# A change to a kernel

A Trainium2 kernel in Tile. Each change is traced through the code before it is run; then its result is given, and at the end why.

## The inputs

The reference program's inputs, by name, type and shape:

~~~text
x: float32 [64, 32, 256]
ctx_512: float32 [64, 257, 64]
L0_xattn_Wq: float32 [256, 256]
L0_xattn_Wkv_expand: float32 [512, 64]
L0_xattn_Wout: float32 [256, 256]
L0_attn_g_norm: float32 [256]
L0_attn_Wq: float32 [256, 2048]
L0_attn_Wkv: float32 [256, 256]
L0_attn_Wout: float32 [2048, 256]
L0_attn_g_out: float32 [256]
L0_ffn_Wr: float32 [16, 256]
L0_ffn_br: float32 [16]
L0_ffn_W1: float32 [1024, 256]
L0_ffn_W2: float32 [256, 1024]
L1_xattn_Wq: float32 [2048, 256]
L1_xattn_w_kc_q: float32 [16, 128, 192]
L1_xattn_w_kc_kv: float32 [16, 128, 64]
L1_xattn_W_qr: float32 [16, 192, 64]
L1_xattn_W_kr: float32 [16, 64, 64]
L1_xattn_Wo: float32 [256, 2048]
L1_attn_Wq: float32 [16, 256, 16]
L1_attn_bq: float32 [16, 16]
L1_attn_Wk: float32 [4, 256, 16]
L1_attn_bk: float32 [4, 16]
L1_attn_Wv: float32 [4, 256, 16]
L1_attn_bv: float32 [4, 16]
L1_ffn_router_w: float32 [256, 8]
L1_ffn_gate_w: float32 [8, 256, 512]
L1_ffn_up_w: float32 [8, 256, 512]
L1_ffn_down_w: float32 [8, 512, 256]
~~~

## The kernel

This version passes the check below. Parts that the changes do not touch are left out, as marked.

~~~python
from contextlib import ExitStack
import concourse.bass as bass
import concourse.tile as tile
from concourse import mybir
from concourse._compat import with_exitstack
F32 = mybir.dt.float32
AF = mybir.ActivationFunctionType
ALU = mybir.AluOpType
AX = mybir.AxisListType
PSUM = bass.MemoryType.PSUM
P = 128
B, S, D = 64, 32, 256
NT = B * S // P
NG = NT // 4
KC = D // P
NKV, DC = 257, 64
NH = 16
# ... lines 18 to 20 left out
DP = D + 4
# ... lines 22 to 27 left out
V_GOUT, V_BR, V_BV, V_GN, V_BQ, V_BK = 0, 256, 272, 336, 338, 340
V_N = 342
def bc(ap, axis, n):
    shape = list(ap.shape)
    shape.insert(axis, n)
    return ap.unsqueeze(axis).to_broadcast(shape)
@with_exitstack
def perceiver_kernel(ctx: ExitStack, tc: tile.TileContext, a: dict, out: bass.AP):
    nc = tc.nc
    const = ctx.enter_context(tc.tile_pool(name="const", bufs=1))
    xtp = ctx.enter_context(tc.tile_pool(name="xtp", bufs=2))
    xnp = ctx.enter_context(tc.tile_pool(name="xnp", bufs=4))
# ... lines 40 to 49 left out
        return pool.tile(shape, F32, name=name)
    def sm(name, shape):
        return small.tile(shape, F32, tag=name.split("_")[0], name=name)
    cst = const.tile([P, C_N], F32, name="cst")
    xf = [const.tile([P, DP], F32, tag=f"x{t}", name=f"x{t}") for t in range(NT)]
    xs = [x[:, :D] for x in xf]
# ... lines 56 to 67 left out
    for o in range(KC):
        nc.sync.dma_start(
            a_kv[0:DC, o * P : (o + 1) * P].rearrange("p (r z) -> p r z", r=4),
# ... lines 71 to 74 left out
    def load_ctxa(g):
        src_ = a["ctxa"].rearrange("d (t c) -> d t c", c=P)[:, 4 * g : 4 * g + 4, :]
        nc.sync.dma_start(ctxa[0:DC, 4 * g : 4 * g + 4, :], src_)
        nc.sync.dma_start(ctxa[DC:P, 4 * g : 4 * g + 4, 0:64], src_[:, :, 64:P])
# ... lines 79 to 81 left out
    vec = const.tile([P, V_N], F32, name="vec")
    nc.sync.dma_start(vec, a["vecs"])
    for t in range(4, NT):
        nc.sync.dma_start(xs[t], a["x"][t * P : (t + 1) * P, :])
    for g in range(1, NG):
# ... lines 87 to 91 left out
    m4 = cst[:, C_M4 : C_M4 + 4]
    caus = cst[:, C_CAUS : C_CAUS + S]
    desc = cst[:, C_DESC : C_DESC + 16]
    pad = const.tile([P, DP], F32, name="pad")
    nc.vector.memset(pad, 0.0)
    nc.vector.memset(pad[:, D : D + 1], 2.0 * B * S)
    srt = dram.tile([NR, DP], F32, name="srt")
# ... lines 99 to 106 left out
    def rstd_of(mv, n, name, power=False):
        if power:
            rs = sm(f"lnr_{name}", [P, n])
            nc.gpsimd.tensor_scalar(rs, mv[:, :, 1], EPS, None, ALU.add)
            nc.gpsimd.tensor_tensor(rs, rs, mhalf[:, 0:n], ALU.pow)
            return rs
        ve = sm(f"lnv_{name}", [P, n])
        nc.vector.tensor_scalar_add(ve, mv[:, :, 1], EPS)
        sd = sm(f"lns_{name}", [P, n])
        nc.scalar.activation(sd, ve, AF.Sqrt)
        rs = sm(f"lnr_{name}", [P, n])
        nc.vector.reciprocal(rs, sd)
        return rs
    def stats(mv_slot, src, name):
# ... lines 121 to 159 stand in the diff
            tp = ps.tile([P, 512], F32, tag="mm", name=f"tp_{name}{g}_{k}")
            for i in range(4):
                nc.tensor.transpose(
                    tp[:, i * P : (i + 1) * P], xn[i][:, k * P : (k + 1) * P], ident
                )
            if gain is None:
                nc.scalar.copy(xT[:, k, :], tp)
            else:
                nc.scalar.activation(xT[:, k, :], tp, AF.Copy, scale=gain[:, k : k + 1])
        return xT
    def transposed_part(xn, xT, ps, k, name):
        tp = ps.tile([P, 512], F32, tag="mm", name=f"tp_{name}_{k}")
        for i in range(4):
            nc.tensor.transpose(tp[:, i * P : (i + 1) * P], xn[i][:, k * P : (k + 1) * P], ident)
        nc.scalar.copy(xT[:, k, :], tp)
    def softmax_rows(s_ps, t, work, name):
        s = work.tile([P, NH, S], F32, tag="s", name=f"s_{name}{t}")
        nc.vector.scalar_tensor_tensor(
            s.rearrange("p (r h) k -> p r (h k)", r=4),
            s_ps[:, :, :P],
            0.25,
            bc(caus4, 1, 4),
            ALU.mult,
            ALU.add,
        )
# ... lines 185 to 196 stand in the diff
        for c in range(4):
            nc.tensor.transpose(pt[:, c * P : (c + 1) * P], sf[:, c * P : (c + 1) * P], ident)
        pT = work.tile([P, 4, P], F32, tag="pT", name=f"pT_{name}{t}")
        nc.scalar.copy(pT.rearrange("p c q -> p (c q)"), pt)
        return pT
    mask2 = const.tile([P, 2], F32, name="mask2")
    nc.vector.tensor_reduce(
        mask2, m8.rearrange("p (r w) -> p w r", r=4), AX.X, ALU.add
    )
    caus4 = const.tile([P, P], F32, name="caus4")
    nc.vector.tensor_copy(caus4.rearrange("p (h k) -> p h k", h=4), bc(caus, 1, 4))
    def by_pairs(dst, src_):
        for k in range(KC):
            for o in range(KC):
                nc.sync.dma_start(
# ... lines 212 to 219 stand in the diff
                    rs = slice(32 * r, 32 * r + 32)
# ... lines 221 to 227 stand in the diff
                    )
        return s_ps
    gn = vec[:, V_GN : V_GN + KC]
    latT = {}
    keys = {}
    mbw = ExitStack()
    mbp = mbw.enter_context(tc.tile_pool(name="mbp", bufs=8))
    wb0 = ExitStack()
    kvp = wb0.enter_context(tc.tile_pool(name="wB0", bufs=2))
    def keys_norm(g):
        latT[g] = ln_group(g, "b", twice=True, act=True, power=g == 0)
    def keys_turn(g, ps):
        latT[g] = transposed(latT[g], ps, g, "b", gain=gn)
    def keys_of(g, ps, part):
        xT = latT[g]
        if part == 0:
            keys[g] = kvp.tile([P, 4, D], F32, tag="kv", name=f"kvb{g}"), sm(f"ssk_b{g}", [P, 4])
        kv, ssk = keys[g]
        for i in range(2 * part, 2 * part + 2):
            kv_ps = ps.tile([P, D], F32, tag="mm", name=f"kvp{g}_{i}")
# ... lines 248 to 255 left out
            nc.scalar.copy(kv[:, i, :], kv_ps)
            junk = kvp.tile([P, P], F32, tag="junk", name=f"junkb{g}_{i}")
            nc.scalar.activation(junk, kv[:, i, :P], AF.Square, accum_out=ssk[:, i : i + 1])
        if part == 1:
            sk = sm(f"sk_b{g}", [P, 4])
            nc.scalar.activation(sk, ssk, AF.Sqrt, bias=keps, scale=1.0 / 16.0)
            rk = sm(f"rk_b{g}", [P, 4])
            nc.vector.reciprocal(rk, sk)
# ... lines 264 to 266 left out
    def turn_keys(g, ps):
        kv = keys[g]
        kT_ps = ps.tile([P, 512], F32, tag="mm", name=f"kTp{g}")
        for i in range(4):
            nc.tensor.transpose(kT_ps[:, i * P : (i + 1) * P], kv[:, i, :P], ident)
        kT = kvp.tile([P, 512], F32, tag="kT", name=f"kTb{g}")
        nc.vector.tensor_copy(kT, kT_ps)
        keys[g] = kT, kv
    with tc.tile_pool(name="wA", bufs=2) as work, tc.tile_pool(
# ... lines 276 to 282 stand in the diff
        nc.sync.dma_start(b_kv, a["b_wkv"].rearrange("(k p) o -> p k o", p=P))
        b_o = weight(wabp, "b_o", [P, NH, D])
        nc.sync.dma_start(b_o, a["b_wo"].rearrange("(h p) o -> p h o", p=P))
        c_1 = weight(wcp, "c_1", [P, KC, 1024])
        nc.sync.dma_start(c_1, a["c_w1T"].rearrange("(k p) o -> p k o", p=P))
# ... lines 288 to 291 left out
        feats, sc, vals, turned, ctxo = {}, {}, {}, {}, {}
        def group(g, part):
            if g >= NG:
                return
            if g not in feats:
                qT = work.tile([P, KC, 512], F32, tag="qT", name=f"qTa{g}")
# ... lines 298 to 304 stand in the diff
                if part == 1:
                    q_ps = ps2.tile([P, 512], F32, tag="mm", name=f"qa{g}_{o}")
                    for k in range(KC):
                        nc.tensor.matmul(
                            q_ps, a_q[:, k, osl], xT[:, k, :], start=(k == 0), stop=(k == KC - 1)
                        )
                    nc.scalar.copy(qT[:, o, :], q_ps)
                if part == 2:
                    k_ps = ps2.tile([P, 512], F32, tag="mm", name=f"ka{g}_{o}")
                    nc.tensor.matmul(
                        k_ps,
                        a_kv[0:DC, osl],
                        ctxa[0:DC, 4 * g : 4 * g + 4, :],
# ... lines 318 to 320 left out
                    for w in range(2):
                        nc.scalar.activation(
                            kd[:, o, :, w, :],
                            k_ps.rearrange("p (b k) -> p b k", b=16),
                            AF.Copy,
                            scale=mask2[:, w : w + 1],
                        )
# ... lines 328 to 336 stand in the diff
            v_ps = [ps2.tile([P, 512], F32, tag="mm", name=f"va{t}_{z}") for z in range(2)]
            for jj in range(2):
                for z in range(2):
                    zs = slice(64 * z, 64 * z + 64)
                    for r in range(4):
                        nc.tensor.matmul(
                            v_ps[z][32 * r : 32 * r + 32, jj * D : (jj + 1) * D],
                            ctxa[zs, t, jj * S : (jj + 1) * S],
                            a_kv[zs, D : 2 * D],
                            start=True,
                            stop=True,
                            tile_position=(64 * z, 32 * r),
                        )
            for z in range(2):
                for jj in range(2):
                    nc.vector.tensor_tensor(
                        vd[:, 2 * z + jj],
                        v_ps[z][:, jj * D : (jj + 1) * D].rearrange(
                            "p (c h d) -> p c h d", c=4, h=4
                        ),
                        bc(bc(m4, 2, 16), 1, 4),
                        ALU.mult,
                    )
        def gather(t):
            pT, vd = turned.pop(t), vals.pop(t)
            o_ps = ps1.tile([P, KC, P], F32, tag="o", name=f"oa{t}")
            for j in range(4):
                for c in range(4):
                    p0 = 64 * (c % 2)
                    nc.tensor.matmul(
                        o_ps[p0 : p0 + 64, c // 2, j * S : (j + 1) * S],
                        vd[:, j, c].rearrange("p h d -> p (h d)"),
                        pT[:, c, j * S : (j + 1) * S],
                        start=True,
                        stop=True,
                    )
            oT = ctxo[t] = work.tile([P, KC, P], F32, tag="oT", name=f"oTa{t}")
            nc.scalar.copy(oT, o_ps)
        def project(t):
            oT = ctxo.pop(t)
            y_ps = ps1.tile([P, D], F32, tag="o", name=f"ya{t}")
            for k in range(KC):
                nc.tensor.matmul(
                    y_ps, oT[:, k, :], a_o[:, k, :], start=(k == 0), stop=(k == KC - 1)
                )
            nc.vector.tensor_add(xs[t], xs[t], y_ps)
# ... lines 383 to 392 stand in the diff
            12: [lambda: keys_of(0, ps2, 0)],
            13: [lambda: keys_of(0, ps2, 1)],
            15: [lambda: turn_keys(0, ps2)],
        }
        for t in range(NT + 2):
            if t + 1 < NT:
                score(t + 1)
            if t > 1:
                project(t - 2)
# ... lines 402 to 411 stand in the diff
    maskd = [dram.tile([16, 512], F32, name=f"maskd{g}") for g in range(NG)]
    choice = {}
    def choose_norm(g, act=True):
        choice[g] = ln_group(g, "r", act=act)
    def choose_turn(g, ps, work):
        xn = choice[g]
        xT = choice[g] = work.tile([P, KC, 512], F32, tag="xTr", name=f"xTr{g}", bufs=1)
        for k in range(KC):
            tp = ps.tile([P, 512], F32, tag="mm", name=f"tpr{g}_{k}")
            for i in range(4):
                nc.tensor.transpose(
                    tp[:, i * P : (i + 1) * P], xn[i][:, k * P : (k + 1) * P], ident
                )
            nc.scalar.copy(xT[:, k, :], tp)
        return xT
    def choose_blocks(g, ps, work):
        xT = choice[g]
        lg = work.tile([P, 4, 16], F32, tag="lg", name=f"lgc{g}", bufs=1)
        l_ps = ps.tile([P, 4, 16], F32, tag="mm", name=f"lpc{g}")
# ... lines 431 to 439 left out
        nc.vector.tensor_tensor(lg, l_ps, bc(vec[:, V_BR : V_BR + 16], 1, 4), ALU.add)
        mx = sm(f"mxc_{g}", [P, 4])
        nc.vector.tensor_reduce(mx, lg, AX.X, ALU.max)
        nc.vector.tensor_tensor(lg, lg, bc(mx, 2, 16), ALU.subtract)
        nc.scalar.activation(lg, lg, AF.Exp)
        su = sm(f"suc_{g}", [P, 4])
        nc.vector.tensor_reduce(su, lg, AX.X, ALU.add)
        ri = sm(f"ric_{g}", [P, 4])
        nc.vector.reciprocal(ri, su)
        nc.vector.tensor_tensor(lg, lg, bc(ri, 2, 16), ALU.mult)
        mask = work.tile([P, 4, 16], F32, tag="mask", name=f"maskc{g}", bufs=1)
        choice[g] = lg, mx, mask
    def choose_best(g, work, rounds):
        lg, mx, mask = choice[g]
        for r in rounds:
            nc.vector.tensor_reduce(mx, lg, AX.X, ALU.max)
            eq = work.tile([P, 4, 16], F32, tag="eq", name=f"eqc{g}_{r}", bufs=1)
            nc.vector.tensor_tensor(eq, lg, bc(mx, 2, 16), ALU.is_equal)
            nc.vector.tensor_tensor(eq, eq, bc(desc, 1, 4), ALU.mult)
            m2 = sm(f"m2c_{g}_{r}", [P, 4])
            nc.vector.tensor_reduce(m2, eq, AX.X, ALU.max)
# ... lines 461 to 470 left out
        mT_ps = ps.tile([16, 512], F32, tag="mm", name=f"mTp{g}")
# ... lines 472 to 476 left out
    def spread_to(mb, g, f):
        src = maskd[g].rearrange("(f z) t -> z f t", z=2)
# ... lines 479 to 524 left out
    def fetch(t, work):
        ct = work.tile([P, 2, NKV], F32, tag="rct", name=f"rct{t}", bufs=1)
        rt = work.tile([P, 2, NKV], F32, tag="rrt", name=f"rrt{t}", bufs=1)
        for z in range(2):
            src = a["ctxT"][:, 4 * t + 2 * z : 4 * t + 2 * z + 2, :]
# ... lines 530 to 553 left out
    with tc.tile_pool(name="wB", bufs=2) as work, tc.tile_pool(
        name="psB", bufs=1, space=PSUM
    ) as ps1, tc.tile_pool(name="psB2", bufs=2, space=PSUM) as ps2, tc.manual_schedule(
        engines={
# ... lines 558 to 562 left out
    ):
# ... lines 564 to 585 left out
        def query_part(n_):
# ... lines 587 to 590 left out
                queries[pair] = work.tile([P, NH, 256], F32, tag="qT", name=f"qTb{pair}")
            qT = queries[pair]
            xT = latT[pair // 2]
            c0 = 256 * (pair % 2)
            q_ps = ps2.tile([P, 2, 256], F32, tag="mm", name=f"qb{pair}_{h2}")
# ... lines 596 to 616 left out
        def similar(t):
            g, i = divmod(t, 4)
            kT = keys[g][0]
            qT, q2 = queries[t // 2], squares.pop(t)
            s_ps = ps1.tile([P, 512], F32, tag="S", name=f"Sb{t}")
# ... lines 622 to 642 left out
        def scale(t):
            s_ps, rq = sims[t]
            nc.vector.reciprocal(rq, rq)
            pT = sims[t] = work.tile([P, 512], F32, tag="pT", name=f"pTb{t}")
            nc.vector.tensor_tensor(pT, s_ps, rq, ALU.mult)
        def power(t):
            nc.scalar.activation(sims[t], sims[t], AF.Exp)
        def share(t):
            pT = sims[t]
            den = ps1.tile([P, 512], F32, tag="W", name=f"denb{t}", bufs=4)
            nc.tensor.matmul(den, blk, pT, start=True, stop=True)
            rd = work.tile([P, 512], F32, tag="rq", name=f"rdb{t}")
            nc.vector.reciprocal(rd, den)
            nc.vector.tensor_tensor(pT, pT, rd, ALU.mult)
        def gather(t):
            g, i = divmod(t, 4)
            kv, pT = keys[g][1], sims.pop(t)
            oT = ctxo[t] = work.tile([P, NH, P], F32, tag="oT", name=f"oTb{t}", bufs=1)
            av = [ps1.tile([P, 512], F32, tag="W", name=f"avb{t}_{j}", bufs=4) for j in range(4)]
            for j in range(4):
                jsl = slice(j * S, (j + 1) * S)
                nc.tensor.matmul(av[j], kv[jsl, i, P:], pT[jsl, :], start=True, stop=True)
            for j in range(4):
                jsl = slice(j * S, (j + 1) * S)
                avr = av[j].rearrange("p (h q) -> p h q", h=NH)
                if j % 2 == 0:
                    nc.vector.tensor_copy(oT[:, :, jsl], avr)
                else:
                    nc.scalar.copy(oT[:, :, jsl], avr)
# ... lines 672 to 678 left out
        def norm_stats(t):
            mv = sm(f"lnm_bo{t}", [P, 1, 2])
            stats(mv[:, 0, :], outs[t], f"bo{t}")
            ve = sm(f"lnv_bo{t}", [P, 1])
# ... lines 683 to 686 left out
        def norm_out(t):
            y_ps, mv, sd = outs.pop(t)
            rs = sm(f"lnr_bo{t}", [P, 1])
# ... lines 690 to 697 left out
        for n_ in range(AHEAD):
# ... lines 699 to 701 left out
        steps = {}
# ... lines 703 to 731 left out
        def spread(g):
            mb = []
            for f in range(8):
                mb.append(mbp.tile([P, 512], F32, tag="mb", name=f"mb{g}_{f}"))
# ... lines 736 to 795 left out
    with tc.tile_pool(name="wC", bufs=2) as work, tc.tile_pool(
        name="psC", bufs=2, space=PSUM
    ) as ps2, tc.manual_schedule(
        engines={mybir.EngineType.PE, mybir.EngineType.Activation}
    ):
# ... lines 801 to 920 left out
        xT = xT_c1
        rot0 = d_context(
            0, w1.tile([P, 4, NKV], F32, name="ct_d0"), w1.tile([P, 4, 2, DC], F32, name="na_d0")
        )
        for g in range(1, NG):
            hs = []
            for f in range(8):
                hs.append(work.tile([P, 512], F32, tag="h", name=f"hc{g}_{f}", bufs=9))
                hidden(g, f, xT, mb[f], hs[f], ps2, "h")()
            if g == 1:
                mb = spread(2)
                xn = ln_group(2, "c", power=True)
# ... lines 933 to 935 left out
            if g == 3:
                xn = ln_group(0, "d", power=True)
# ... lines 938 to 943 left out
            for i in range(4):
                output(g, hs, i, ps2, "y")
                if (g, i) == (1, 1):
                    xT = transposed(xn, ps2, 2, "c")
# ... lines 948 to 952 left out
                if g == 3 and i == 0:
                    latT[0] = transposed(xn, ps2, 0, "d")
# ... lines 955 to 964 left out
    with mbw, wd1:
# ... lines 966 to 968 left out
        with tc.tile_pool(name="wD", bufs=2) as work, tc.tile_pool(
            name="psD", bufs=1, space=PSUM
        ) as ps1, tc.tile_pool(
            name="psD2", bufs=2, space=PSUM
        ) as ps2, tc.manual_schedule(engines={mybir.EngineType.PE}):
# ... lines 974 to 987 stand in the diff
                        q_ps,
                        (e_q if part == 1 else e_k)[:, k, o * P : (o + 1) * P],
                        xT[:, k, :],
                        start=(k == 0),
                        stop=(k == KC - 1),
                    )
                if part == 1:
                    nc.scalar.activation(
                        qT[:, o, :], q_ps, AF.Identity, bias=e_b[:, 0, o : o + 1]
                    )
                else:
                    for w in range(2):
                        nc.scalar.activation(
                            kd[:, o, :, w, :],
                            q_ps.rearrange("p (b k) -> p b k", b=16),
                            AF.Identity,
                            scale=mask2[:, w : w + 1],
                            bias=e_bk[:, o, w : w + 1],
# ... lines 1006 to 1017 left out
            nc.vector.tensor_reduce(of4, ident.rearrange("p (z k) -> p z k", k=4), AX.X, ALU.add)
            nc.vector.tensor_reduce(
                maskj, of4.rearrange("p (r j) -> p j r", r=4)[:, 0:4], AX.X, ALU.add
# ... lines 1021 to 1025 left out
            def last_part(t, o_ps):
                for r in range(4):
                    rs = slice(32 * r, 32 * r + 32)
                    nc.tensor.matmul(
                        o_ps[rs, 1, 0:S],
                        plast[t % 3][rs, :],
                        ident[rs, rs],
# ... lines 1033 to 1049 left out
                    queries[gh] = work.tile([P, 8, 8, S], F32, tag="qT", name=f"qTd{gh}")
                d_queries(gh, r2, ps1, "mm")
            def score(b):
                ct = rot[b // 4][0]
                qT = queries[b // 8]
                probs[b] = pb = work.tile([P, 2, 2, NKV], F32, tag="pp", name=f"pp{b}", bufs=3)
                for u in range(2):
                    s_ps = ps2.tile([P, 2, 512], F32, tag="S", name=f"Sd{b}_{u}")
# ... lines 1058 to 1070 left out
                    for hh in range(2):
                        nc.scalar.activation(
# ... lines 1073 to 1075 left out
                            bias=nm[:, hh : hh + 1],
# ... lines 1077 to 1088 left out
            def turn(b):
                pT = work.tile([P, 2, 512], F32, tag="pT", name=f"pTd{b}")
                for c in range(2):
# ... lines 1092 to 1101 left out
                    else:
                        nc.vector.tensor_copy(pT[:, c, :], pt)
                o_ps = ps1.tile([P, 2, 256], F32, tag="o", name=f"od{b}")
                if b % 4 == 0 and b > 0:
                    last_part(b // 4 - 1, o_ps)
                del probs[b]
                probsT[b] = pT, o_ps
            def gather(b):
                t, j = divmod(b, 4)
                if j == 0:
                    ctxo[t] = work.tile([P, 8, P], F32, tag="co", name=f"co{t}")
                na, (pT, o_ps) = rot[t][1], probsT.pop(b)
                for c in range(2):
                    for hh in range(2):
                        nc.tensor.matmul(
                            o_ps[64 * hh : 64 * hh + 64, 0, :],
                            na[:, j, c, :],
                            pT[:, c, hh * 256 : (hh + 1) * 256],
                            start=(c == 0),
                            stop=(c == 1),
                        )
                nc.vector.tensor_copy(
                    ctxo[t][:, :, j * S : (j + 1) * S],
                    o_ps[:, 0, :].rearrange("p (r q) -> p r q", r=8),
                )
            def project(t):
                co = ctxo.pop(t)
                y_ps = ps1.tile([P, D], F32, tag="mm", name=f"yd{t}")
# ... lines 1130 to 1133 left out
                nc.tensor.matmul(
                    y_ps,
                    lastT.pop(t).rearrange("p j q -> p (j q)"),
# ... lines 1137 to 1140 left out
                nc.vector.tensor_add(xs[t], xs[t], y_ps)
# ... lines 1142 to 1145 left out
            steps, lat = {}, {}
            for g in range(1, NG):
                b0 = 16 * (g - 1)
                steps[b0 + 1] = lambda g=g: lat.update({g: ln_group(g, "d", power=g == 3)})
                def half(k, g=g):
                    if k == 0:
                        latT[g] = xtp.tile([P, KC, 512], F32, tag="xT", name=f"xT_d{g}")
                    transposed_part(lat[g], latT[g], ps1, k, f"d{g}")
# ... lines 1154 to 1162 stand in the diff
                    else e_features(0, z // KC, z % KC, ps1)
                )
            for b in range(NB + 2):
                if b % 4 == 1 and b // 4 + 2 < NT:
                    rotated(b // 4 + 2)
# ... lines 1168 to 1173 left out
                if 1 <= b <= NB:
                    gather(b - 1)
                if b % 4 == 3 or b == NB - 2:
                    r0 = b // 4 * NE * P if b % 4 == 3 else NE * B * S
                    nc.sync.dma_start(
                        srt[r0 : r0 + NE * P].rearrange("(j p) c -> p j c", p=P), bc(pad, 1, NE)
                    )
                if b in steps:
                    steps[b]()
# ... lines 1183 to 1188 left out
                elif b == NB:
                    last_part(NT - 1, ps1.tile([P, 2, 256], F32, tag="o", name="odl"))
                if b == 40:
                    nc.gpsimd.tensor_tensor(e_bk, bc(e_b[:, 1], 2, 2), bc(mask2, 1, KC), ALU.mult)
                if b == 16:
# ... lines 1194 to 1196 left out
                    for k in range(KC):
                        for z in range(4):
                            o, w = divmod(z, 2)
# ... lines 1200 to 1208 left out
                    for z, v0 in enumerate((V_BQ, V_BK)):
# ... lines 1210 to 1217 left out
                    e_v = wep.tile([P, KC, DC], F32, name="e_v")
# ... lines 1219 to 1223 left out
    for e in range(NE):
        for n_, (key, k_) in enumerate((("f_wg", KC), ("f_wu", KC), ("f_wd", 4))):
            nc.sync.dma_start(
                fw[:, e * FE + n_ * 1024 : e * FE + n_ * 1024 + 1024].rearrange(
# ... lines 1228 to 1248 left out
    cum = w1.tile([P, NT + 1, NE], F32, name="cum")
    nc.vector.memset(cum[:, 0, :], 0.0)
    slots = w1.tile([P, NT], mybir.dt.uint32, name="slots")
    for t in range(NT):
        nc.gpsimd.tensor_copy(xf[t][:, D : D + 1], token[:, t : t + 1])
# ... lines 1254 to 1263 stand in the diff
            if part == 0:
                e_group_start(g)
                for k in range(KC):
                    transposed_part(lat.pop(g) if k else lat[g], feats[g][2], ps2, k, f"e{g}")
# ... lines 1268 to 1343 stand in the diff
            for k in range(KC):
                tp = ps2.tile([P, 512], F32, tag="mm", name=f"tpf{ts[0]}_{k}")
                for i in range(len(ts)):
                    nc.tensor.transpose(
                        tp[:, i * P : (i + 1) * P], xn[i][:, k * P : (k + 1) * P], ident
                    )
                nc.scalar.copy(xT[:, k, : len(ts) * P], tp[:, : len(ts) * P])
        def route(ts):
            n_, t0 = len(ts), ts[0]
            xT = rows.pop(ts)
            l_ps = ps2.tile([P, n_, NE], F32, tag="mm", name=f"lpf{t0}")
            for i in range(n_):
# ... lines 1356 to 1363 left out
            rt = sm(f"rtf_{t0}", [P, n_, NE])
            nc.scalar.activation(rt, l_ps, AF.Exp, scale=-1.0)
            nc.vector.tensor_scalar_add(rt, rt, 1.0)
            nc.vector.reciprocal(rt, rt)
            mx = sm(f"mxf_{t0}", [P, n_])
            nc.vector.tensor_reduce(mx, rt, AX.X, ALU.max)
            nc.vector.tensor_tensor(rt, rt, bc(mx, 2, NE), ALU.is_equal)
            nc.vector.tensor_tensor(rt, rt, bc(desc[:, 0:NE], 1, n_), ALU.mult)
            m2 = sm(f"m2f_{t0}", [P, n_])
            nc.vector.tensor_reduce(m2, rt, AX.X, ALU.max)
            nc.vector.tensor_tensor(
                oh[:, t0 : t0 + n_, :], rt, bc(m2, 2, NE), ALU.is_equal
            )
            for i, t in enumerate(ts):
                nc.vector.tensor_add(cum[:, t + 1, :], cum[:, t, :], oh[:, t, :])
                nc.gpsimd.tensor_copy(xf[t][:, D + 1 : D + 2], mx[:, i : i + 1])
        def send(ts):
            n_ = len(ts)
            gs = slice(ts[0], ts[0] + n_)
            rank = ps2.tile([P, n_ * NE], F32, tag="mm", name=f"rank{ts[0]}")
# ... lines 1384 to 1389 left out
            sl = sm(f"slr_{ts[0]}", [P, n_, NE])
            nc.vector.tensor_tensor(
                sl, rank.rearrange("p (t e) -> p t e", e=NE), bc(base, 1, n_), ALU.add
            )
            nc.vector.tensor_tensor(sl, sl, oh[:, gs, :], ALU.mult)
            slf = sm(f"slf_{ts[0]}", [P, n_])
            nc.vector.tensor_reduce(slf, sl, AX.X, ALU.add)
            nc.vector.tensor_copy(slots[:, gs], slf)
            for t in ts:
                d = nc.gpsimd.indirect_dma_start(
                    out=srt,
                    out_offset=bass.IndirectOffsetOnAxis(ap=slots[:, t : t + 1], axis=0),
                    in_=xf[t],
                    in_offset=None,
                ).ins
                for e in sent:
                    tc.declare_no_dep(d, e.name, reason="rows of different tokens")
                sent.append(d)
        def count():
            cnt = ps2.tile([P, NE], F32, tag="mm", name="cnt")
            nc.tensor.matmul(cnt, one, cum[:, NT, :], start=True, stop=True)
            n_t = w1.tile([P, NE, NT], F32, name="n_t")
            nc.vector.tensor_tensor(n_t, bc(cnt, 2, NT), bc(n128, 1, NE), ALU.is_gt)
            tiles = w1.tile([P, NE], F32, name="tiles")
            nc.vector.tensor_reduce(tiles, n_t, AX.X, ALU.add)
            nc.vector.tensor_scalar_mul(tiles, tiles, float(P))
            last = w1.tile([P, NE], F32, name="last")
            nc.vector.tensor_tensor_scan(last, one[:, 0:NE], tiles, 0.0, ALU.mult, ALU.add)
            L = NE - 1
            te = w1.tile([P, NS, L], F32, name="te")
            nc.vector.tensor_tensor(te, bc(ntile, 2, L), bc(last[:, 0:L], 1, NS), ALU.is_ge)
            tef = w1.tile([P, NS], F32, name="tef")
            nc.vector.tensor_reduce(tef, te, AX.X, ALU.add)
            nc.vector.tensor_tensor(te, te, bc(tiles[:, 0:L], 1, NS), ALU.mult)
            row = w1.tile([P, NS], F32, name="row")
            nc.vector.tensor_reduce(row, te, AX.X, ALU.add)
            nc.vector.tensor_sub(row, ntile, row)
            nc.vector.scalar_tensor_tensor(row, tef, float(B * S), row, ALU.mult, ALU.add)
# ... lines 1428 to 1434 left out
        for g in range(3):
            for z, step in enumerate((route_norm, route_turn, route, send)):
                routing[4 * g + 5 + z] = [(step, tuple(range(4 * g, 4 * g + 4)))]
        most, rest = (12, 13, 14), (15,)
        routing[15].append((route_norm, most))
        routing[16] += [(route_turn, most), (route_norm, rest)]
# ... lines 1441 to 1461 stand in the diff
    we0.close()
    with tc.tile_pool(name="wF", bufs=2) as work:
        landed = mybir.DependencyInfo(mybir.DependencyClass.Sync, mybir.DependencyReason.DATA)
        with tc.tile_pool(name="psF", bufs=2, space=PSUM) as ps2, tc.manual_schedule(
            engines={mybir.EngineType.PE}
        ):
            def fetch_rows(j):
                r = work.tile([P, DP], F32, tag="r", name=f"r{j}", bufs=4)
                row = nc.sync.value_load(rowi[0:1, j : j + 1], min_val=0, max_val=NR - P)
                ld = nc.sync.dma_start(r, srt[bass.ds(row, P), :]).ins
                for d in sent:
                    tc.add_manual_dep(ld, d.name, landed, reason="rows of any token")
                xn = work.tile([P, D], F32, tag="xn", name=f"xns{j}")
                nc.vector.tensor_scalar(
                    xn, r[:, :D], r[:, D + 2 : D + 3], r[:, D + 3 : D + 4], ALU.mult, ALU.add
# ... lines 1477 to 1480 left out
                for k in range(KC):
                    nc.tensor.transpose(tp[:, k, :], xn[:, k * P : (k + 1) * P], ident)
                xT = work.tile([P, KC, P], F32, tag="xTs", name=f"xTs{j}")
                nc.scalar.copy(xT, tp)
# ... lines 1485 to 1527 left out
            for j in range(NS + 1):
# ... lines 1529 to 1543 left out
                if j > 0:
                    r, ti, _ = rows_of.pop(j - 1)
# ... lines 1546 to 1630 left out
~~~

## The check

Each version is built for the chip and then run in the instruction-level simulator with its race detector on. The run must end, and the outputs must be finite and agree with the reference within bounds. A version can fail by a data race, a semaphore race, a deadlock, NaN or inf, wrong values, a read of memory that it has not written, or a refusal by the build. The simulator fills memory that was never written with NaN and refuses most reads of bytes that still belong to an earlier tile. Tile gives a tile its slot at its first write; tiles of one tag take their slots in the order in which the code first writes them, while other ready work may be reordered; a deadlock over slots is found when the kernel is built.

## Change 1, to the kernel above

~~~diff
--- before.py
+++ after.py
@@ -121,39 +121,40 @@
         st = sm(f"lnb_{name}", [P, 6])
         nc.vector.bn_stats(st, src)
         nc.vector.bn_aggr(mv_slot, st)
+    def ln_scale(mv, name, twice=False, power=False):
+        rs = rstd_of(mv, 4, name, power)
+        if twice:
+            v2 = sm(f"lnw_{name}", [P, 4, 2])
+            nc.vector.tensor_tensor(v2[:, :, 1], mv[:, :, 1], rs, ALU.mult)
+            nc.vector.tensor_tensor(v2[:, :, 1], v2[:, :, 1], rs, ALU.mult)
+            rs2 = rstd_of(v2, 4, f"{name}b", power)
+            nc.vector.tensor_tensor(rs2, rs2, rs, ALU.mult)
+            rs = rs2
+        sh = sm(f"lnh_{name}", [P, 4])
+        nc.vector.scalar_tensor_tensor(sh, mv[:, :, 0], -1.0, rs, ALU.mult, ALU.mult)
+        return rs, sh
+    def ln_out(x_, rs, sh, i, name, act=False):
+        y = xnp.tile([P, D], F32, tag="xn", name=f"xn_{name}_{i}")
+        if act:
+            nc.scalar.activation(
+                y, x_, AF.Identity, scale=rs[:, i : i + 1], bias=sh[:, i : i + 1]
+            )
+        else:
+            nc.vector.scalar_tensor_tensor(
+                y,
+                x_,
+                rs[:, i : i + 1],
+                sh[:, i : i + 1].to_broadcast([P, D]),
+                ALU.mult,
+                ALU.add,
+            )
+        return y
     def ln_group(g, name, twice=False, act=False, power=False):
         mv = sm(f"lnm_{name}{g}", [P, 4, 2])
         for i in range(4):
             stats(mv[:, i, :], xs[4 * g + i], f"{name}{g}_{i}")
-        rs = rstd_of(mv, 4, f"{name}{g}", power)
-        if twice:
-            v2 = sm(f"lnw_{name}{g}", [P, 4, 2])
-            nc.vector.tensor_tensor(v2[:, :, 1], mv[:, :, 1], rs, ALU.mult)
-            nc.vector.tensor_tensor(v2[:, :, 1], v2[:, :, 1], rs, ALU.mult)
-            rs2 = rstd_of(v2, 4, f"{name}{g}b", power)
-            nc.vector.tensor_tensor(rs2, rs2, rs, ALU.mult)
-            rs = rs2
-        sh = sm(f"lnh_{name}{g}", [P, 4])
-        nc.vector.scalar_tensor_tensor(sh, mv[:, :, 0], -1.0, rs, ALU.mult, ALU.mult)
-        xn = []
-        for i in range(4):
-            y = xnp.tile([P, D], F32, tag="xn", name=f"xn_{name}{g}_{i}")
-            x_ = xs[4 * g + i]
-            if act:
-                nc.scalar.activation(
-                    y, x_, AF.Identity, scale=rs[:, i : i + 1], bias=sh[:, i : i + 1]
-                )
-            else:
-                nc.vector.scalar_tensor_tensor(
-                    y,
-                    x_,
-                    rs[:, i : i + 1],
-                    sh[:, i : i + 1].to_broadcast([P, D]),
-                    ALU.mult,
-                    ALU.add,
-                )
-            xn.append(y)
-        return xn
+        rs, sh = ln_scale(mv, f"{name}{g}", twice, power)
+        return [ln_out(xs[4 * g + i], rs, sh, i, f"{name}{g}", act) for i in range(4)]
     def transposed(xn, ps, g, name, gain=None):
         xT = xtp.tile([P, KC, 512], F32, tag="xT", name=f"xT_{name}{g}")
         for k in range(KC):
@@ -185,12 +186,7 @@
         mx = sm(f"mx_{name}{t}", [P, NH])
         nc.vector.tensor_reduce(mx, s, AX.X, ALU.max)
         nc.gpsimd.tensor_tensor(s, s, bc(mx, 2, S), ALU.subtract)
-        nc.scalar.activation(s, s, AF.Exp)
-        su = sm(f"su_{name}{t}", [P, NH])
-        nc.vector.tensor_reduce(su, s, AX.X, ALU.add)
-        ri = sm(f"ri_{name}{t}", [P, NH])
-        nc.vector.reciprocal(ri, su)
-        return s, ri
+        return s
     def heads_on_partitions(s, ps, t, work, name):
         pt = ps.tile([P, 512], F32, tag="PT", name=f"ptp_{name}{t}")
         sf = s.rearrange("p h k -> p (h k)")
@@ -212,8 +208,7 @@
                     dst[:, k, o * P : (o + 1) * P].rearrange("p (r z) -> p r z", r=4),
                     src_[k * P : (k + 1) * P, :].rearrange("p (r o z) -> p o r z", r=4, o=2)[:, o],
                 )
-    def scores(ps, qT, kd, i, name):
-        s_ps = ps.tile([P, 4, 512], F32, tag="S", name=f"S_{name}")
+    def scores(s_ps, qT, kd, i):
         for o in range(KC):
             for j in range(4):
                 for r in range(4):
@@ -221,7 +216,7 @@
                     nc.tensor.matmul(
                         s_ps[j * S : (j + 1) * S, r, o * 64 : (o + 1) * 64],
                         qT[rs, o, i * P + j * S : i * P + (j + 1) * S],
-                        kd[rs, o, 4 * i + j].rearrange("p w k -> p (w k)"),
+                        kd[rs, o % kd.shape[1], 4 * i + j].rearrange("p w k -> p (w k)"),
                         start=True,
                         stop=True,
                         tile_position=(32 * r, 32 * j),
@@ -276,7 +271,14 @@
         name="psA", bufs=1, space=PSUM
     ) as ps1, tc.tile_pool(
         name="psA2", bufs=2, space=PSUM
-    ) as ps2, tc.manual_schedule(engines={mybir.EngineType.PE}):
+    ) as ps2, tc.manual_schedule(
+        engines={
+            mybir.EngineType.PE,
+            mybir.EngineType.DVE,
+            mybir.EngineType.Activation,
+            mybir.EngineType.Pool,
+        }
+    ):
         b_q = weight(wabp, "b_q", [P, KC, 2048])
         nc.sync.dma_start(b_q, a["b_wq"].rearrange("(k p) o -> p k o", p=P))
         b_kv = const.tile([P, KC, D], F32, name="b_kv")
@@ -298,7 +300,9 @@
                 kd = work.tile([P, KC, 16, 2, S], F32, tag="kd", name=f"kda{g}")
                 feats[g] = [qT, kd, None]
             if part == 0:
-                feats[g][2] = transposed(ln_group(g, "a", power=True), ps2, g, "a")
+                feats[g][2] = transposed(lat.pop(g), ps2, g, "a")
+            if part == 3 and g + 1 < NG:
+                lat[g + 1] = ln_group(g + 1, "a", power=True)
             qT, kd, xT = feats[g]
             for o in range(KC):
                 osl = slice(o * P, (o + 1) * P)
@@ -328,9 +332,17 @@
         def score(t):
             g, i = divmod(t, 4)
             qT, kd, _ = feats[g]
-            s_ps = scores(ps1, qT, kd, i, f"a{t}")
+            s_ps = ps1.tile([P, 4, 512], F32, tag="S", name=f"S_a{t}")
+            scores(s_ps, qT, kd, i)
             sc[t] = softmax_rows(s_ps, t, work, "a")
-            s, ri = sc[t]
+        def power(t):
+            nc.scalar.activation(sc[t], sc[t], AF.Exp)
+        def share(t):
+            s = sc[t]
+            su = sm(f"su_a{t}", [P, NH])
+            nc.vector.tensor_reduce(su, s, AX.X, ALU.add)
+            ri = sm(f"ri_a{t}", [P, NH])
+            nc.vector.reciprocal(ri, su)
             nc.gpsimd.tensor_tensor(s, s, bc(ri, 2, S), ALU.mult)
         def values(t):
             vd = vals[t] = work.tile([P, 4, 4, 4, NH], F32, tag="vd", name=f"vda{t}", bufs=3)
@@ -383,10 +395,14 @@
         warm = ps2.tile([P, 256], F32, tag="mm", name="warm")
         for _ in range(18):
             nc.tensor.matmul(warm, pad[:, 0:P], pad[:, 0:256], start=True, stop=True)
+        lat = {0: ln_group(0, "a", power=True)}
         for part in (0, 1, 2):
             group(0, part)
         score(0)
         values(0)
+        power(0)
+        lat[1] = ln_group(1, "a", power=True)
+        share(0)
         first = {
             9: [lambda: keys_norm(0)],
             11: [lambda: keys_turn(0, ps2)],
@@ -402,10 +418,14 @@
             if t + 1 < NT:
                 values(t + 1)
             if t < NT:
-                turned[t] = heads_on_partitions(sc.pop(t)[0], ps1, t, work, "a")
+                turned[t] = heads_on_partitions(sc.pop(t), ps1, t, work, "a")
+            if t + 1 < NT:
+                power(t + 1)
             if 1 <= t <= NT:
                 gather(t - 1)
             group(t // 4 + 1, t % 4)
+            if t + 1 < NT:
+                share(t + 1)
             for step in first.get(t, ()):
                 step()
     wa.close()
@@ -974,14 +994,30 @@
             we0 = ExitStack()
             e_w = we0.enter_context(tc.tile_pool(name="wE0", bufs=2, side="right"))
             feats = {}
+            vd = [
+                e_w.tile([P, 4, 4, 4, NH + 1], F32, name=f"vde{z}", bufs=1) for z in range(3)
+            ]
+            def e_values():
+                for vd_ in vd:
+                    nc.gpsimd.memset(vd_, 0.0)
+                    nc.gpsimd.tensor_copy(
+                        vd_.rearrange("p j c h d -> p (j c) h d")[:, :, :, NH], bc(m4, 1, 16)
+                    )
+            def e_bias(g):
+                for t in range(4 * g, 4 * g + 4):
+                    x4 = xs[t].rearrange("p (c h d) -> p c h d", c=4, h=4)
+                    bv = vec[:, V_BV : V_BV + DC].rearrange("p (c d) -> p c d", c=4)
+                    nc.gpsimd.tensor_tensor(x4, x4, bc(bv, 2, 4), ALU.add)
             def e_group_start(g):
                 feats[g] = (
                     e_w.tile([P, KC, 512], F32, tag="qT", name=f"qTe{g}"),
-                    e_w.tile([P, KC, 16, 2, S], F32, tag="kd", name=f"kde{g}"),
+                    e_w.tile([P, 1, 16, 2, S], F32, tag="kd", name=f"kde{g}"),
                     xtp.tile([P, KC, 512], F32, tag="xT", name=f"xT_e{g}"),
                 )
             def e_features(g, part, o, ps):
                 qT, kd, xT = feats[g]
+                if part == 2 and o > 0:
+                    return
                 q_ps = ps.tile([P, 512], F32, tag="mm", name=f"qe{g}_{o}_{part}")
                 for k in range(KC):
                     nc.tensor.matmul(
@@ -1154,9 +1190,12 @@
                 steps[b0 + 3] = lambda half=half: half(0)
                 steps[b0 + 7] = lambda half=half: half(1)
             steps[48] = lambda: lat.update(e=ln_group(0, "e", power=True))
+            steps[49] = lambda: e_bias(0)
+            steps[53] = e_values
             steps[50] = lambda: e_group_start(0)
             steps[61] = lambda: lat.update(e1=ln_group(1, "e", power=True))
-            for z, b_ in enumerate((51, 55, 56, 58, 59, 60)):
+            steps[62] = lambda: e_bias(1)
+            for z, b_ in enumerate((51, 55, 56, 58, 59)):
                 steps[b_] = lambda z=z: (
                     transposed_part(lat["e"], feats[0][2], ps1, z, "e0")
                     if z < KC
@@ -1254,10 +1293,16 @@
     with tc.tile_pool(name="wE", bufs=2) as work, tc.tile_pool(
         name="psE", bufs=1, space=PSUM
     ) as ps1, tc.tile_pool(name="psE2", bufs=2, space=PSUM) as ps2, tc.manual_schedule(
-        engines={mybir.EngineType.PE}
+        engines={
+            mybir.EngineType.PE,
+            mybir.EngineType.DVE,
+            mybir.EngineType.Activation,
+            mybir.EngineType.Pool,
+        }
     ):
-        sc, vals, turned = {}, {}, {}
+        sc, turned, mvs = {}, {}, {}
         lat[1] = lat["e1"]
+        s_all = ps1.tile([P, 4, 512], F32, name="S_e")
         def group(g, part):
             if g >= NG:
                 return
@@ -1268,76 +1313,94 @@
             if part in (1, 2):
                 for o in range(KC):
                     e_features(g, part, o, ps2)
-            if part == 3 and g + 1 < NG:
-                lat[g + 1] = ln_group(g + 1, "e", power=True)
+        def norm(g, part):
+            if g >= NG:
+                return
+            if part == 0:
+                mvs[g] = sm(f"lnm_e{g}", [P, 4, 2])
+            if part < 2:
+                for i in (2 * part, 2 * part + 1):
+                    stats(mvs[g][:, i, :], xs[4 * g + i], f"e{g}_{i}")
+            if part == 1:
+                mvs[g] = ln_scale(mvs[g], f"e{g}", power=True)
+            if part == 2:
+                lat[g] = [ln_out(xs[4 * g + i], *mvs[g], i, f"e{g}") for i in range(4)]
+            if part == 3:
+                e_bias(g)
         def score(t):
             g, i = divmod(t, 4)
             qT, kd, xT = feats[g]
-            s_ps = scores(ps1, qT, kd, i, f"e{t}")
-            sc[t] = softmax_rows(s_ps, t, work, "e")
-            v_ps = ps2.tile([P, 4, DC], F32, tag="mm", name=f"ve{t}")
+            scores(s_all, qT, kd, i)
+            sc[t] = softmax_rows(s_all, t, work, "e")
+        def power(t):
+            nc.scalar.activation(sc[t], sc[t], AF.Exp)
+        def values(t):
+            g, i = divmod(t, 4)
+            v_ps = s_all[:, t % 2, P : P + 4 * DC].rearrange("p (j d) -> p j d", j=4)
             for j in range(4):
                 for k in range(KC):
                     for r in range(4):
                         nc.tensor.matmul(
                             v_ps[32 * r : 32 * r + 32, j, :],
-                            xT[:, k, i * P + j * S : i * P + (j + 1) * S],
+                            feats[g][2][:, k, i * P + j * S : i * P + (j + 1) * S],
                             e_v[:, k, :],
                             start=(k == 0),
                             stop=(k == KC - 1),
                         )
-            vb = work.tile([P, 4, DC], F32, tag="vb", name=f"vbe{t}", bufs=1)
-            nc.vector.tensor_tensor(vb, v_ps, bc(vec[:, V_BV : V_BV + DC], 1, 4), ALU.add)
-            vd = vals[t] = work.tile([P, 4, 4, 4, NH], F32, tag="vd", name=f"vde{t}", bufs=3)
-            for j in range(4):
-                nc.gpsimd.tensor_tensor(
-                    vd[:, j],
-                    bc(vb[:, j, :].rearrange("p (g d) -> p g d", g=4), 2, 4),
-                    bc(bc(m4, 2, 16), 1, 4),
-                    ALU.mult,
-                )
+            return v_ps
+        def place_values(t, v_ps):
+            for r in range(4):
+                rs = slice(32 * r, 32 * r + 32)
+                dst = vd[t % 3][rs].rearrange("p j c h d -> p (j c) h d")[:, :, r, :NH]
+                src = v_ps[rs].rearrange("p j (c d) -> p (j c) d", c=4)
+                if r == 0:
+                    nc.vector.tensor_copy(dst, src)
+                else:
+                    nc.scalar.copy(dst, src)
         def gather(t):
-            pT, vd, ri = turned.pop(t), vals.pop(t), sc.pop(t)[1]
-            o_ps = ps1.tile([P, D], F32, tag="o", name=f"oe{t}")
+            pT = turned.pop(t)
+            o_ps = ps1.tile([P, NH, NH + 1], F32, tag="o", name=f"oe{t}")
             for c in range(4):
                 for j in range(4):
                     nc.tensor.matmul(
-                        o_ps[j * S : (j + 1) * S, c * 64 : (c + 1) * 64],
+                        o_ps[j * S : (j + 1) * S, 4 * c : 4 * c + 4, :],
                         pT[:, c, j * S : (j + 1) * S],
-                        vd[:, j, c].rearrange("p h d -> p (h d)"),
+                        vd[t % 3][:, j, c].rearrange("p h d -> p (h d)"),
                         start=True,
                         stop=True,
                     )
+            ri = sm(f"ri_e{t}", [P, NH])
+            nc.vector.reciprocal(ri, o_ps[:, :, NH])
             on = work.tile([P, D], F32, tag="on", name=f"one{t}", bufs=1)
             nc.vector.tensor_tensor(
-                on.rearrange("p (h d) -> p h d", h=NH),
-                o_ps.rearrange("p (h d) -> p h d", h=NH),
-                bc(ri, 2, 16),
-                ALU.mult,
+                on.rearrange("p (h d) -> p h d", h=NH), o_ps[:, :, :NH], bc(ri, 2, 16), ALU.mult
             )
             nc.gpsimd.tensor_tensor(xs[t], xs[t], on, ALU.add)
         rows = {}
         sent = []
         def route_stats(t):
-            rows[t] = sm(f"lnm_f{t}", [P, 1, 2])
-            stats(rows[t][:, 0, :], xs[t], f"f{t}")
+            g, i = divmod(t, 4)
+            if i == 0:
+                rows[g] = sm(f"lnf_{g}", [P, 4, 2])
+            stats(rows[g][:, i, :], xs[t], f"f{t}")
         def route_norm(ts):
+            g, i0 = divmod(ts[0], 4)
             n_ = len(ts)
-            mv = sm(f"lnq_f{ts[0]}", [P, n_, 2])
-            for i, t in enumerate(ts):
-                nc.gpsimd.tensor_copy(mv[:, i, :], rows[t][:, 0, :])
+            mv = rows[g][:, i0 : i0 + n_, :]
+            sc2 = sm(f"lnq_f{ts[0]}", [P, 4, 2])
             rs = rstd_of(mv, n_, f"f{ts[0]}", True)
-            sh = sm(f"lnh_f{ts[0]}", [P, n_])
-            nc.vector.scalar_tensor_tensor(sh, mv[:, :, 0], -1.0, rs, ALU.mult, ALU.mult)
+            nc.vector.tensor_copy(sc2[:, :n_, 0], rs)
+            nc.vector.scalar_tensor_tensor(
+                sc2[:, :n_, 1], mv[:, :, 0], -1.0, rs, ALU.mult, ALU.mult
+            )
             rows[ts] = []
             for i, t in enumerate(ts):
                 y = xnp.tile([P, D], F32, tag="xn", name=f"xn_f{t}")
                 nc.scalar.activation(
-                    y, xs[t], AF.Identity, scale=rs[:, i : i + 1], bias=sh[:, i : i + 1]
+                    y, xs[t], AF.Identity, scale=sc2[:, i, 0:1], bias=sc2[:, i, 1:2]
                 )
                 rows[ts].append(y)
-                nc.gpsimd.tensor_copy(xf[t][:, D + 2 : D + 3], rs[:, i : i + 1])
-                nc.gpsimd.tensor_copy(xf[t][:, D + 3 : DP], sh[:, i : i + 1])
+                nc.gpsimd.tensor_copy(xf[t][:, D + 2 : DP], sc2[:, i, :])
         def route_turn(ts):
             xn = rows[ts]
             xT = rows[ts] = work.tile([P, KC, 512], F32, tag="xTf", name=f"xTf{ts[0]}", bufs=1)
@@ -1441,21 +1504,33 @@
         routing[17] = [
             (route, most), (route_turn, rest), (send, most), (route, rest), (send, rest)
         ]
+        v_ps = {}
         score(0)
+        v_ps[0] = values(0)
+        power(0)
         group(1, 0)
         group(1, 1)
+        place_values(0, v_ps.pop(0))
         for t in range(NT + 1):
             if t + 1 < NT:
                 score(t + 1)
+            if t > 0:
+                gather(t - 1)
+            if t + 1 < NT:
+                v_ps[t + 1] = values(t + 1)
             if t < NT:
-                turned[t] = heads_on_partitions(sc[t][0], ps1, t, work, "e")
+                turned[t] = heads_on_partitions(sc.pop(t), ps1, t, work, "e")
+            if t + 1 < NT:
+                power(t + 1)
             if t > 1:
                 group(t // 4 + 1, t % 4)
-            if t > 0:
-                gather(t - 1)
-                route_stats(t - 1)
+            norm(t // 4 + 2, t % 4)
             for step, ts in routing.get(t, ()):
                 step(ts)
+            if t + 1 < NT:
+                place_values(t + 1, v_ps.pop(t + 1))
+            if t > 0:
+                route_stats(t - 1)
         for step, ts in routing[NT + 1]:
             step(ts)
         rowi, tei = count()
~~~

### Trace

1. Hunks in order.
- H1: `ln_group` is split into `ln_scale` and `ln_out`; tags lnw, lnh, xn.
- H2: `softmax_rows` returns `s` before Exp.
- H3: `scores` takes `s_ps` from its caller; `kd` is indexed `o % kd.shape[1]`.
- H4: phase A gets a manual schedule on PE, DVE, Activation, Pool.
- H5 to H8: phase A gets a `lat` dict, `power` and `share`; `ln_group(g + 1)` moves to part 3.
- H9: three persistent `vd` tiles [P,4,4,4,17], `e_values`, `e_bias`; E `kd` shrinks to one chunk; `e_features` returns early for part 2, o > 0.
- H10: D steps 49, 53, 62 are added; step 60 is dropped.
- H11: phase E gets four manual engines and one PSUM tile `s_all`; also `norm`, `values` into `s_all[:, t % 2, 128:384]`, `place_values`, `o_ps` [P,16,17], tags lnf and lnq.
- H12: new E loop order.

2. H1 to H3. The instructions and tags match the old `ln_group`. In A, `kd.shape[1]` is 2, so the index is unchanged. In E both chunks read chunk 0, written by `e_features(g, 2, 0)`. D steps z=2..4 give (part, o) = (1,0), (1,1), (2,0), so group 0 has it. The layout of `e_k` is in lines left out, so equality of its two chunks is not judged.

3. Phase A, xn slots (`bufs=4`). `lat[0]` is read by `group(0,0)`. `lat[1]` is written before the loop and read at t=0. `lat[2]` is written at t=3 and read at t=4; `lat[3]` at t=7 and t=8. At t=11, g+1 = 4 is skipped. `keys_norm(0)` at t=9 finds the slots released at t=8. Each writer follows the previous set's readers in program order.

4. Phase A, tag s (`bufs=2`). `score(t+1)` takes the slot of s(t-1), last read by the transposes of trip t-1. Per tile the order is score, power, share in trip t, then `heads_on_partitions` in trip t+1. Exp and the normalising multiply precede the transposes, so A keeps its arithmetic.

5. `e_bias` placement. Group 0's norm is at step 48 and its bias at 49; group 1's are at 61 and 62. Is the bias added before the norm reads `xs`? No: `norm(2, 2)` at t=2 issues `ln_out` and `norm(2, 3)` at t=3 adds the bias; group 3 uses t=6 and t=7. The gathers of group 2 start at t=9. The view `p (c h d)` adds `bv[c, d]` to head 4c+h, as the old `vb` broadcast did. Probabilities sum to 1, so adding the bias to the residual is equivalent.

6. E `lat` and xn slots. `lat[1]` is consumed by `group(1,0)` before the loop. `lat[2]` is written at t=2 and popped at t=4. `route_norm` of group 0 runs at t=5 and turns at t=6. `lat[3]` is written by `norm(3,2)` at t=6, which precedes the routing step in program order: `norm(t // 4 + 2, t % 4)` stands above `for step, ts in routing.get(t, ())`.

7. Following that trip. `routing[4*g+5+z]` with g=0 gives route_norm at 5 (z=0) and route_turn at 6 (z=1). At t=5 four xn tiles `xn_f0..3` fill all four slots. At t=6, `norm(6//4+2, 6%4)` = `norm(3, 2)` writes four more xn tiles on DVE (`ln_out`, act False). They need the slots of `xn_f0..3`, which are released only after the transposes of `route_turn`, issued later in the same trip on PE. Is that a cycle? It is one only if those transposes need DVE work queued after `ln_out`, since DVE is now held to program order.

8. What the transposes of `route_turn` at t=6 wait on. Their inputs `xn_f*` come from Activation at t=5. Their `tp` tiles have tag mm in `ps2` (`bufs=2`). The earlier mm users are `group(2,2)` at t=6, which allocates one `q_ps` (o=0) read by Activation, and `group(2,1)` at t=5, also read by Activation. Both precede in Activation order. The k=0 transposes go to `tpf0_0` and k=1 to `tpf0_1`; the second takes the slot of the key `q_ps`, freed by activations before `norm`. Earlier PE work in trip 6 depends on DVE instructions issued before `ln_out`. The copies `nc.scalar.copy(xT[:, k, ...], tp...)` are not needed to release xn. So PE runs all eight transposes without later DVE work, and DVE resumes. No cycle forms here.

9. Next holder. `lat[3]` occupies the four slots from t=6 until `group(3,0)` at t=8. `route_norm` of group 1 is at t=9, with its turn at 10. `most` is normed at 15 with three tiles; group 2's turn was at 14. At 16 `route_turn(most)` precedes `route_norm(rest)`. These are all in order.

10. Statistics timing. `route_stats(t-1)` now follows routing. At t=5 `route_norm` needs tiles 0..3, whose stats were issued by t=4. At t=15 `most` = 12, 13, 14, but `route_stats(14)` is issued at the end of trip 15, after `for step, ts in routing.get(t, ())`. The line `routing[15].append((route_norm, most))` is unchanged, falling between hunks. Earlier, `route_stats(t - 1)` ran before routing in the same trip.

11. Following it. `rows[3]` = `lnf_3` [P,4,2] is allocated at t=13 by `route_stats(12)`; slot 1 is written at t=14. At t=15 `mv = rows[3][:, 0:3, :]` is read by `rstd_of` (`nc.gpsimd.tensor_scalar(rs, mv[:, :, 1], ...)`) and by the `scalar_tensor_tensor`. Column i=2 has no writer yet; Tile orders the later `bn_aggr` after these reads. Likewise `rest` at t=16 reads slot 3 before `route_stats(15)` at the end of trip 16. The printed hunk starting at 1441 shows only `routing[17]`, and lines 1434 to 1440 are printed unchanged, so nothing shifts these steps. The read takes bytes never written under `lnf_3`: lnf is a new tag with four tiles, and the pool's `bufs` is left out, so the bytes are either fresh or those of an earlier lnf tile.

12. PSUM in E. `s_all` takes 4 banks, PT 1, o 1 (272 fp32, 1088 bytes), mm 2: 8 in total. Scores write columns 0:128 of each bank and values 128:384. The `start` of a later score clears bits, not data, per the Trainium skill's "PSUM — Partial Sum Buffer". The value groups (k=0,1) for each j and r complete with no other matmul on their quadrant in between. Engines on one bank of one tensor are serialised by Tile.

13. `vd`. It is zeroed with mask columns at step 53. `place_values` writes head r on quadrant r only. Slot t%3 is rewritten at trip t+2, after `gather(t)` at trip t+1. Column NH yields the row sums, and with max subtracted each sum is at least 1. SBUF grows by 13056 bytes during D while `kd` shrinks by 8192; the total cannot be formed.

14. Forecast. Steps 3 to 9 show no slot cycle. The certain fault is step 11: `route_norm(most)` reads the unwritten statistics of tile 14 on every schedule. It should show as a refused read of unwritten or earlier-tile bytes, or else as NaN flowing into routing. A build refusal for space is possible but not shown.

Verdict before the run: it reads memory that it has not written, or goes out of bounds (chance of passing: 4 in 100).

### Result

The version read memory that it had not written, or went out of bounds.

~~~text
RuntimeError: Attempt to read data for sbuf tensor lnf_3_11174 (id: 1639) accessed memory that's partially uninitialized
~~~

## Trying a fix

Step 11 found this: `lnf_3` is its `rows[3]`, partly written when `route_norm(most)` reads tile 14's column; `rest` repeats it with tile 15. Only these calls run before their last statistics. Issuing `route_stats(t - 1)` before routing cures both and leaves routing dates alone.

~~~diff
--- before.py
+++ after.py
@@ -1526,10 +1526,10 @@
                 group(t // 4 + 1, t % 4)
             norm(t // 4 + 2, t % 4)
+            if t > 0:
+                route_stats(t - 1)
             for step, ts in routing.get(t, ()):
                 step(ts)
             if t + 1 < NT:
                 place_values(t + 1, v_ps.pop(t + 1))
-            if t > 0:
-                route_stats(t - 1)
         for step, ts in routing[NT + 1]:
             step(ts)
~~~

Statistics 14 and 15 now precede `route_norm` in trips 15 and 16. `lnf_1` is first written while `lnf_0` still awaits its reader, so two slots are needed; the old code held `rs` and `rs2`, both of tag lnr, at once in the same pool, so they exist. The `route_turn` transposes do not need the statistics moved in their own trip, so no new slot cycle appears. The main remaining risk is a later value fault or race that the stopped run hid. Chance of passing: 83 in 100.

The patched version passed the check.

In the pass the check found no further fault behind the refused read; the patched version was not run on a chip. The try counted the slots of `lnf` in a pool whose `bufs` stands on lines left out; the passing build settles that there are enough. The cure is real, but it orders more than needed: the statistics precede routing in every trip from 1, while only trips 15 and 16 require it. It gives up part of the change's late placement on DVE. A trip guard on the moved call, or later routing dates, would be another place.

## Why change 1 failed

Tile draws dependencies from program order, so a read placed before its writer in the code is not held for it. Before the change `route_stats(t - 1)` stood above the routing loop, which protected the unchanged line `routing[15].append((route_norm, most))`. A chip would be harmed too: stale bytes would set the scale and shift of tiles 14 and 15.

The trace in hindsight. The forecast was right, and steps 10 and 11 decided it.

Step 11 is false in one number: "lines 1434 to 1440 are printed unchanged" counts line 1434, which is left out; the printed lines are 1435 to 1440, and they hold the deciding routing steps.

The first run settles the space doubt of step 13 and the slot cycle of step 7, since the build succeeded. The pass bears out that values agree with one key chunk, whose `e_k` layout step 2 left on omitted lines.

To carry over. When a producer call is moved later, or a consumer earlier, inside a software-pipelined loop, run each scheduled consumer against it by trip number, above all the shortened tail steps, where a consumer is scheduled in the same trip as the last entry it reads.
